# A change to a kernel

A Trainium2 kernel in raw Bass. Each change is traced through the code before it is run; then its result is given, and at the end why.

## The inputs

The reference program's inputs, by name, type and shape:

~~~text
L0_attn_x: float32 [4, 1024, 128]
L0_attn_qkv_w: float32 [384, 128]
L0_attn_proj_w: float32 [128, 128]
L0_attn_proj_b: float32 [128]
L0_attn_slopes: float32 [16]
L0_ffn_gate: float32 [8, 128]
L0_ffn_corr_bias: float32 [8]
L0_ffn_w1: float32 [8, 64, 64]
L0_ffn_w2: float32 [8, 64, 64]
L0_ffn_fc1_w: float32 [64, 128]
L0_ffn_fc2_w: float32 [128, 64]
L0_ffn_up_w: float32 [512, 128]
L0_ffn_down_w: float32 [128, 512]
~~~

## The kernel

This version passes the check below. Parts that the changes do not touch are left out, as marked.

~~~python
from contextlib import ExitStack
import numpy as np
import concourse.bass as bass
from concourse import mybir
F32 = mybir.dt.float32
BF16 = mybir.dt.bfloat16
ALU = mybir.AluOpType
ACT = mybir.ActivationFunctionType
AX = mybir.AxisListType
P = 128
BATCH, SEQ, DIM = 4, 1024, 128
HEADS = 16
HD = DIM // HEADS
HALF = HD // 2
EXPERTS, LATENT, INTER, SHARED = 8, 64, 64, 512
GROUPS = 2
PER_GROUP = EXPERTS // GROUPS
HIDDEN = SHARED + EXPERTS * INTER
HT = HIDDEN // P
ST = SHARED // P
CHUNK = 512
TILES = CHUNK // P
CHUNKS = BATCH * SEQ // CHUNK
HALVES = SEQ // CHUNK
GH = 4
HG = HEADS // GH
NGRP = BATCH * HG
KT = SEQ // P
PARTS = 3
VW = HD + 1
EPS = 1e-5
SCALE = HD ** -0.5
QK_ROWS = PARTS * PARTS * HD
SHIFT_ROW = QK_ROWS
PLAIN_K = SHIFT_ROW + PARTS
BIAS_ROW = 96
BIAS_ROWS = PARTS + KT * PARTS + PARTS
FULL_K = BIAS_ROW + BIAS_ROWS
SHIFT_LIMIT = 32.0
SLOTS = 3
PSTEPS = 4
FILL_FROM = 8
UNITS = KT * GH
ROUTE_STEPS = 15
class Chunk:
    def __init__(self, pair, k):
        self.pair, self.k = pair, k
        self.n = 2 * pair + k
        self.batch = pair + k // 2
        self.half = k % 2
        self.seen = self.batch + 1
        self.loads_ahead = not (isinstance(self.n, int) and self.n + 2 >= CHUNKS)
        self.at_least = self.n if isinstance(pair, int) else 2 + k
    def next(self, by=1):
        return Chunk(self.pair, self.k + by)
# ... lines 56 to 65 left out
def shape_constants():
# ... lines 67 to 73 left out
    block, r = pos // P, pos % P
# ... lines 75 to 84 left out
    for row in range(BIAS_ROWS):
        last = row >= BIAS_ROWS - PARTS
# ... lines 87 to 96 left out
def program(nc, io, consts, out):
    ctx = ExitStack()
    with ctx:
        def sb(name, shape, dt=F32):
            return ctx.enter_context(nc.sbuf_tensor(name, shape, dt))
        def sem(name):
            return ctx.enter_context(nc.semaphore(name))
        x1_dram = nc.dram_tensor("x1_scratch", [BATCH * SEQ, DIM], F32)
        part_dram = [nc.dram_tensor(f"{n}_parts", [PARTS, BATCH * DIM, SEQ], BF16) for n in "qk"]
        shift_dram = nc.dram_tensor("shift_parts", [PARTS, BATCH * HEADS, SEQ], BF16)
        v_dram = nc.dram_tensor("v_scratch", [NGRP, P, KT, GH * VW], F32)
        o_dram = nc.dram_tensor("o_scratch", [BATCH * HEADS, VW, SEQ], F32)
        x_tiles = io["L0_attn_x"].rearrange("b (h t p) c -> (b h) p t c", p=P, t=TILES)
        x1_tiles = x1_dram[:, :].rearrange("(n t p) c -> n p t c", p=P, t=TILES)
# ... lines 111 to 113 left out
        shift_group = shift_dram[:, :, :].rearrange("a (g j) t -> g a j t", j=GH)
        shift_heads = shift_dram[:, :, :].rearrange("a (b h) t -> a h b t", b=BATCH)
        shift_rows = shift_dram[:, :, :].rearrange("a (g j) (q r) -> g (j q) a r", j=GH, r=P)
        v_chunk = v_dram[:, :, :, :].rearrange("(b g) p (h k) c -> b h p g (k c)", b=BATCH, h=HALVES)
# ... lines 118 to 125 stand in the diff
        earlier = sb("earlier", [P, EXPERTS, EXPERTS])
        corr = sb("corr", [P, EXPERTS])
        proj_bias = sb("proj_bias", [P, DIM])
        w_in = sb("w_in", [P, HIDDEN])
        w_out = sb("w_out", [P, HT, DIM])
# ... lines 131 to 133 left out
        proj_t = sb("proj_t", [P, DIM])
        headsum = sb("headsum", [P, HEADS], BF16)
        norm_max = sb("norm_max", [HEADS, 2, CHUNKS])
        bound_ok = sb("bound_ok", [1, 1], mybir.dt.int32)
        head_scale = sb("head_scale", [P, BATCH * HEADS, 3])
# ... lines 139 to 146 stand in the diff
            raw_up = tmp("raw_up", [P, ST, DIM])
            raw_w1 = tmp("raw_w1", [P, 4, LATENT])
            raw_w2 = tmp("raw_w2", [LATENT, EXPERTS, INTER])
# ... lines 150 to 154 left out
            raw_proj = tmp("raw_proj", [P, DIM])
# ... lines 156 to 165 left out
            bank = [own.enter_context(nc.psum_tensor(f"prep{i}", [P, CHUNK], F32)) for i in range(8)]
            prep_mm, prep_cp, prep_v = sem("prep_mm"), sem("prep_cp"), sem("prep_v")
            slopes = io["L0_attn_slopes"].rearrange("(a h) -> a h", a=1)
            br = slice(BIAS_ROW, FULL_K)
            loads = [
# ... lines 171 to 175 left out
                (raw_fc2[:, :], io["L0_ffn_fc2_w"]),
                (raw_down[:, :], io["L0_ffn_down_w"]),
# ... lines 178 to 183 stand in the diff
                (slope8[:, :].rearrange("p (b h) -> p b h", b=BATCH), slopes.unsqueeze(1).broadcast_to([P, BATCH, HEADS])),
                (diag[:, :, :], consts["diag"]),
                (headsum_f32[:, :], consts["headsum"]),
                (bias_f32[br, :, :], consts["biasrows"]),
                (bias_sel[br, :], consts["biassel"]),
            ]
            @block.sync
# ... lines 191 to 196 stand in the diff
                tr = nc.tensor.transpose
                for t in range(4):
                    tr(bank[0][:, t * P:(t + 1) * P], raw_up[:, t, :], ident[:, :])
                    tr(bank[1][0:LATENT, t * P:(t + 1) * P], raw_w1[:, t, :], ident[:, :])
# ... lines 201 to 207 stand in the diff
                pe.wait_ge(prep_cp, 1)
                nc.tensor.matmul(bank[5][:, :], raw_fc1[:, :], w1_t[:, :], start=True, stop=True)
                for t in range(4):
                    last = nc.tensor.matmul(bank[6][:, t * P:(t + 1) * P],
                                            raw_w2[:, 2 * t:2 * t + 2, :].rearrange("l e i -> l (e i)"),
                                            fc2_t[:, :], start=True, stop=True)
                last.then_inc(prep_mm, 1)
            @block.vector
            def _(dve):
                v = nc.vector
# ... lines 218 to 233 stand in the diff
                dve.wait_ge(prep_v, 1)
                v.tensor_copy(part_hi[:, :], slope8[:, :]).then_inc(prep_v, 1)
# ... lines 236 to 242 left out
                v.tensor_copy(head_scale[:, :, 0], slope8[:, :]).then_inc(prep_v, 1)
                dve.wait_ge(prep_v, 6)
                done = 6
                for side in range(2):
# ... lines 247 to 249 left out
                    for i, part in enumerate((part_mid, part_low)):
                        done += 1
                        dve.wait_ge(prep_v, done)
                        dst = (rest1, head_scale[:, :, 1 + side])[i]
                        src = (rest2, rest1)[i]
# ... lines 255 to 268 left out
def token_pass(nc, sem, number, env):
    first = number == 1
    ident, earlier, corr = env["ident"], env["earlier"], env["corr"]
    w_in, w_out, gate_t = env["w_in"], env["w_out"], env["gate_t"]
    headsum = env["headsum"]
    qkv_t, rot_t, proj_t, proj_bias = env["qkv_t"], env["rot_t"], env["proj_t"], env["proj_bias"]
    RT = HT - ST
    with ExitStack() as own:
        def sb(name, shape, dt=F32):
            return own.enter_context(nc.sbuf_tensor(f"p{number}_{name}", shape, dt))
        def ps(name, shape):
            return own.enter_context(nc.psum_tensor(f"p{number}_{name}", shape, F32))
        def s(name):
            return sem(f"p{number}_{name}")
# ... lines 283 to 319 left out
        x_loaded = [s("x_loaded0"), s("x_loaded1")]
        half_set = s("half_set")
        rstd_ready = [s("rstd_ready"), s("rstd2_ready")]
        norm_step, norm_ready, turned, xt_ready = s("norm_step"), s("norm_ready"), s("turned"), s("xt_ready")
# ... lines 324 to 327 left out
        sq_pool, sq_act = s("squared_by_pool"), s("squared_by_act")
        ffn_made, res_ready, res_stored = s("ffn_made"), s("res_ready"), s("res_stored")
# ... lines 330 to 375 stand in the diff
                sp.wait_ge(v_ready, c.n + 1)
                for g in range(HG):
                    sp.dma_start(env["v_chunk"][c.batch, c.half][:, g], v_ext[:, g].rearrange("p t c -> p (t c)")
                                 ).then_inc(v_stored, 16)
                for side in range(2):
                    sp.wait_ge(parts_ready[side], c.n + 1)
                    sp.dma_start(env["part_chunk"][side][c.batch, c.half], parts[:, side]
# ... lines 383 to 401 stand in the diff
                    load(c.next(2))
                if first and c.at_least >= 1:
                    store_qkv(c.next(-1))
                sp.wait_ge(res_ready, c.n + 1)
                sp.dma_start((env["x1_tiles"] if first else env["out_tiles"])[c.n], res[:, :, :]
                             ).then_inc(res_stored, 16)
                if first and not end and c.loads_ahead:
                    load_residual(c.next(2))
            def tail(c):
                if first:
                    store_qkv(c)
                    sp.wait_ge(v_stored, 16 * HG * CHUNKS)
                    for side in range(2):
                        sp.wait_ge(parts_stored[side], 16 * CHUNKS)
# ... lines 416 to 418 left out
        def _(pe):
# ... lines 420 to 493 left out
            def norms(c):
                pe.wait_ge(squares_ready, c.n + 1)
                pe.wait_ge(v_ready, c.n + 1)
                pe.wait_ge(turn_ready, 4 * c.n + 4)
                for side in range(2):
                    last = nc.tensor.matmul(ps_q[0:HEADS, side, :], headsum[:, :], squares[:, side, :],
# ... lines 500 to 506 stand in the diff
                gate(Chunk(0, 0))
                turn_gate(Chunk(0, 0))
            def body(c, end):
# ... lines 510 to 537 left out
        def _(act):
            def copy(dst, src):
                return nc.scalar.activation(dst, src, ACT.Copy)
# ... lines 541 to 620 left out
            def lead():
                take_xt(Chunk(0, 0))
                take_logits(Chunk(0, 0))
                exp_logits(Chunk(0, 0))
            def tail(c):
# ... lines 626 to 631 stand in the diff
        def _(pool):
            def power(c, which, step):
                pool.wait_ge(step, 4 * c.n + 4)
                nc.gpsimd.tensor_tensor(rstd[:, which, :], veps[:, which, :], minus_half[:, :],
                                        ALU.pow).then_inc(rstd_ready[which], 1)
            def square(c, m):
# ... lines 638 to 640 left out
                nc.gpsimd.tensor_tensor(hid[:, m, :], relu[:, m, :], relu[:, m, :], ALU.mult).then_inc(sq_pool, 1)
            def k_side(c):
                pool.wait_ge(turn_ready, 4 * c.n + 4)
                nc.gpsimd.tensor_tensor(roped[:, 1, :], turn_a[:, 1, :], turn_b[:, 1, :], ALU.add).then_inc(k_sum, 1)
# ... lines 645 to 650 left out
            def square_qk(c):
                pool.wait_ge(rope_step, 4 * c.n + 1)
                pool.wait_ge(k_sum, c.n + 1)
                if c.at_least >= 1:
                    pool.wait_ge(norms_made, c.n)
                nc.gpsimd.tensor_tensor(squares[:, :, :], roped[:, :, :], roped[:, :, :],
                                        ALU.mult).then_inc(squares_ready, 1)
# ... lines 658 to 675 left out
                        power(c.next(2), 0, norm_step)
                    power(c, 1, norm2_step)
# ... lines 678 to 684 stand in the diff
            v = nc.vector
            def moments(src, which, step, n):
# ... lines 687 to 689 left out
                last.then_inc(step, 1)
                dve.wait_ge(step, at + 1)
# ... lines 692 to 694 left out
                v.tensor_tensor(var_n[:, which, :], stats[:, which, :, 2], stats[:, which, :, 5],
                                ALU.add).then_inc(step, 1)
                dve.wait_ge(step, at + 2)
                v.tensor_scalar(mean[:, which, :], mean2[:, which, :], 0.5, None, ALU.mult)
                v.tensor_tensor(apart2[:, which, :], apart[:, which, :], apart[:, which, :], ALU.mult)
                v.tensor_scalar(var_in[:, which, :], var_n[:, which, :], 1.0 / DIM, EPS, ALU.mult,
                                ALU.add).then_inc(step, 1)
                dve.wait_ge(step, at + 3)
                v.scalar_tensor_tensor(out=veps[:, which, :], in0=apart2[:, which, :], scalar=0.25,
                                       in1=var_in[:, which, :], op0=ALU.mult, op1=ALU.add).then_inc(step, 1)
            def centre(src, dst, which, n, t):
                if t == 0:
                    dve.wait_ge(rstd_ready[which], n + 1)
# ... lines 708 to 714 stand in the diff
                v.tensor_tensor(o_norm[:, :], o_in[:, c.half, :], rden[:, c.half, :], ALU.mult).then_inc(o_ready, 1)
                v.tensor_tensor(x_biased[:, :, :], x_in[:, c.half],
                                proj_bias[:, :].unsqueeze(1).broadcast_to([P, TILES, DIM]),
# ... lines 718 to 726 left out
            def norm(c):
# ... lines 728 to 731 left out
                src = x_ln[:, c.half] if first else x[:, c.half]
# ... lines 733 to 799 left out
            def scale(c, m):
# ... lines 801 to 816 left out
            def rotary(c):
# ... lines 818 to 829 left out
                dve.wait_ge(rope_step, 4 * c.n + 1)
                if c.at_least >= 1:
                    dve.wait_ge(parts_stored[0], 16 * c.n)
                v.tensor_copy(parts[:, 0, 0, :], roped[:, 0, :]).then_inc(rope_step, 1)
                dve.wait_ge(rope_step, 4 * c.n + 2)
                v.tensor_tensor(left[:, 0, :], roped[:, 0, :], parts[:, 0, 0, :], ALU.subtract).then_inc(rope_step, 1)
                dve.wait_ge(rope_step, 4 * c.n + 3)
                v.tensor_copy(parts[:, 0, 1, :], left[:, 0, :]).then_inc(rope_step, 1)
                dve.wait_ge(rope_step, 4 * c.n + 4)
                v.tensor_tensor(parts[:, 0, 2, :], left[:, 0, :], parts[:, 0, 1, :],
                                ALU.subtract).then_inc(parts_ready[0], 1)
            def largest_norms(c):
                dve.wait_ge(norms_made, c.n + 1)
# ... lines 843 to 852 stand in the diff
                if first:
# ... lines 854 to 859 stand in the diff
            def body(c, end):
                if not first and not end:
# ... lines 862 to 879 left out
            def tail(c):
                if first:
                    largest_norms(c.next(-1))
                    for t in range(TILES):
                        norm2(c, t)
# ... lines 885 to 890 stand in the diff
            at = HD * (PARTS * a + b)
# ... lines 892 to 911 stand in the diff
        product = sb("product", [HEADS, BATCH])
        both = sb("both", [HEADS, 2, BATCH])
        bound = sb("bound", [HEADS, BATCH])
        half = sb("half", [HEADS, BATCH])
        within = sb("within", [HEADS, BATCH])
        all_within = sb("all_within", [HEADS, 1])
        minus = sb("minus", [HEADS, BATCH])
# ... lines 919 to 928 stand in the diff
        def _(pool):
            nc.gpsimd.memset(half[:, :], 0.5).then_inc(half_set, 1)
            pool.wait_ge(half_set, 1)
            pool.wait_ge(step, 2)
            nc.gpsimd.tensor_tensor(bound[:, :], product[:, :], half[:, :], ALU.pow).then_inc(rooted, 1)
        @block.tensor
        def _(pe):
            pe.wait_ge(judged, 1)
            nc.tensor.transpose(ps[0:1, 0:HEADS], all_within[:, :], ident[0:HEADS, 0:HEADS]).then_inc(turned, 1)
# ... lines 938 to 944 stand in the diff
            v.tensor_tensor(product[:, :], both[:, 0, :], both[:, 1, :], ALU.mult).then_inc(step, 1)
            dve.wait_ge(rooted, 1)
            v.tensor_scalar(within[:, :], bound[:, :], SHIFT_LIMIT, None, ALU.is_le).then_inc(step, 1)
            dve.wait_ge(step, 3)
            v.tensor_reduce(all_within[:, :], within[:, :], AX.X, ALU.min).then_inc(judged, 1)
            v.tensor_scalar(minus[:, :], bound[:, :], -1.0, None, ALU.mult).then_inc(step, 1)
            dve.wait_ge(step, 4)
            v.tensor_copy(hi[:, :], minus[:, :]).then_inc(step, 1)
            dve.wait_ge(step, 5)
            v.tensor_copy(part[:, 0, :], hi[:, :])
            v.tensor_tensor(left[:, :], minus[:, :], hi[:, :], ALU.subtract).then_inc(step, 1)
            dve.wait_ge(step, 6)
            v.tensor_copy(mid[:, :], left[:, :]).then_inc(step, 1)
            dve.wait_ge(step, 7)
            v.tensor_copy(part[:, 1, :], mid[:, :])
            v.tensor_tensor(part[:, 2, :], left[:, :], mid[:, :], ALU.subtract).then_inc(step, 1)
            dve.wait_ge(step, 8)
            for a in range(PARTS):
                for b in range(BATCH):
                    last = v.tensor_scalar(shift[:, a, b, :], zeros[:, :], part[:, a, b:b + 1], None, ALU.add)
# ... lines 965 to 976 stand in the diff
        def sb(name, shape, dt=F32):
# ... lines 978 to 984 stand in the diff
        rest = sb("rest", [UNITS, P])
# ... lines 986 to 999 stand in the diff
                    load_parts(sp, env, g + 1, q_op, k_op, loaded)
                    sp.wait_ge(shift_ready, g + 1)
                    sp.dma_start(env["shift_rows"][g], shift[:, :, :]).then_inc(shift_stored, 16)
# ... lines 1003 to 1012 stand in the diff
                with pe.Fori(0, NGRP) as g:
                    pe.wait_ge(loaded, 16 * PART_LOADS * (g + 1))
                    pe.wait_ge(bias_set, g + 1)
                    for j in range(GH):
                        for qt in range(KT):
                            u = KT * j + qt
                            pe.wait_ge(reduced, UNITS * g + u + 1)
                            for lo, hi, behind in pieces(qt * P):
                                rows = FULL_K if behind else PLAIN_K
                                last = nc.tensor.matmul(scores[:, u % 2, lo:hi], q_op[0:rows, j, qt * P:(qt + 1) * P],
                                                        k_op[0:rows, j, lo:hi], start=True, stop=True)
                            last.then_inc(scores_made, 1)
                    pe.wait_ge(reduced, UNITS * (g + 1) + 2)
                    nc.tensor.transpose(ps_t[0:UNITS, 0:P], largest[:, :], ident[:, :]).then_inc(turned, 1)
        @block.vector
# ... lines 1028 to 1039 stand in the diff
                            u = KT * j + qt
                            dve.wait_ge(scores_made, UNITS * g + u + 1)
                            block_at = scores[:, u % 2, qt * P:(qt + 1) * P]
                            v.scalar_tensor_tensor(out=block_at, in0=diag[:, 1, :],
                                                   scalar=now[:, par, j, 0:1], in1=block_at,
                                                   op0=ALU.mult, op1=ALU.add).then_inc(diag_added, 1)
# ... lines 1046 to 1049 left out
                    dve.wait_ge(turned, g + 1)
                    v.tensor_scalar(largest_t[:, :], ps_t[0:UNITS, 0:P], -1.0, None, ALU.mult).then_inc(part_step, 1)
# ... lines 1052 to 1058 left out
                    v.tensor_copy(shift[:, 1, :], rest[:, :]).then_inc(part_step, 1)
                    dve.wait_ge(part_step, 4 * g + 4)
                    v.tensor_tensor(shift[:, 2, :], rest[:, :], shift[:, 1, :], ALU.subtract).then_inc(shift_ready, 1)
# ... lines 1062 to 1067 left out
def attention(nc, sem, env):
    diag, head_scale = env["diag"], env["head_scale"]
    with ExitStack() as own:
        def sb(name, shape, dt=F32):
# ... lines 1072 to 1087 stand in the diff
        o_ready, o_stored = s("o_ready"), s("o_stored")
        block = own.enter_context(nc.Block())
        def in_groups(eng, body):
            body(0, 0, 0, False)
            with eng.Fori(0, NGRP // 2 - 1) as pair:
                body(2 * pair + 1, 1, pair, False)
                body(2 * pair + 2, 0, pair + 1, False)
# ... lines 1095 to 1113 stand in the diff
                    sp.wait_ge(scores_made, UNITS * (g + 1))
                    load(g + 2, par)
# ... lines 1116 to 1137 stand in the diff
                    rows = PLAIN_K if ahead else FULL_K
                    last = nc.tensor.matmul(scores[:, u % SLOTS, lo:hi], k_op[par][0:rows, j, kt * P:(kt + 1) * P],
                                            q_op[par][0:rows, j, lo:hi], start=True, stop=True)
                last.then_inc(scores_made, 1)
            def weigh(g, par, seen, kt, half):
                if half == 0:
                    pe.wait_ge(slots_free, SLOTS + UNITS * g + GH * (kt + 1))
                    if kt == 0:
                        pe.wait_ge(v_loaded[par], 16 * (seen + 1))
                if kt == 0:
                    pe.wait_ge(o_ready, 2 * g + 1 + half)
# ... lines 1149 to 1171 left out
        def _(dve):
            v = nc.vector
            def take_scales(g, par):
                v.tensor_copy(now[:, par], head_scale[:, bass.ds(GH * g, GH), :]).then_inc(now_set, 1)
            def read_acc(g):
                dve.wait_ge(steps_free, KT * (g + 1) + PSTEPS)
                dve.wait_ge(o_stored, 16 * GH * g + 1)
                v.tensor_copy(o_out[:, 0:CHUNK], acc[:, 0:CHUNK]).then_inc(o_ready, 1)
                v.tensor_copy(o_out[:, CHUNK:SEQ], acc[:, CHUNK:SEQ]).then_inc(o_ready, 1)
            def body(g, par, seen, end):
                for u in range(UNITS):
                    kt, j = divmod(u, GH)
                    if u == GH + 2 and (not isinstance(g, int) or g > 0):
                        read_acc(g - 1)
                    dve.wait_ge(scores_made, UNITS * g + u + 1)
                    block_at = scores[:, u % SLOTS, kt * P:(kt + 1) * P]
                    v.scalar_tensor_tensor(out=block_at, in0=diag[:, 0, :], scalar=now[:, par, j, 0:1],
# ... lines 1189 to 1206 stand in the diff
        def _(act):
            with act.Fori(0, NGRP) as g:
                for u in range(UNITS):
                    kt, j = divmod(u, GH)
                    if j == 0:
                        act.wait_ge(steps_free, KT * g + kt + 1)
                    act.wait_ge(diag_added, UNITS * g + u + 1)
                    nc.scalar.activation(weights[:, kt % PSTEPS, j, :], scores[:, u % SLOTS, :],
                                         ACT.Exp).then_inc(slots_free, 1)
# ... lines 1216 to 1218 left out
def kernel(**inputs):
# ... lines 1220 to 1222 left out
    arrays, io, consts = {}, {}, {}
    for name in _INS:
        a = np.ascontiguousarray(inputs[name])
        arrays[f"in_{name}_dram"] = a
        io[name] = nc.dram_tensor(f"in_{name}_dram", a.shape, mybir.dt.from_np(a.dtype), kind="ExternalInput").ap()
    for name, a in shape_constants().items():
        arrays[f"const_{name}"] = a
        consts[name] = nc.dram_tensor(f"const_{name}", a.shape, mybir.dt.from_np(a.dtype), kind="ExternalInput").ap()
# ... lines 1231 to 1234 left out
~~~

## The check

Each version is built for the chip and then run in the instruction-level simulator with its race detector on. The run must end, and the outputs must be finite and agree with the reference within bounds. A version can fail by a data race, a semaphore race, a deadlock, NaN or inf, wrong values, a read of memory that it has not written, or a refusal by the build. The simulator fills memory that was never written with NaN and refuses most reads of bytes that still belong to an earlier tile.

## Change 1, to the kernel above

~~~diff
--- before.py
+++ after.py
@@ -118,8 +118,8 @@
         v_group = v_dram[:, :, :, :]
         o_group = o_dram[:, :, :].rearrange("(g j) r t -> g j r t", j=GH)
         rden_dram = nc.dram_tensor("rden_scratch", [BATCH * HEADS, SEQ], F32)
-        den_half = o_dram[:, :, :].rearrange("n r (h t) -> h n r t", h=HALVES)[:, :, HD, :]
-        rden_half = rden_dram[:, :].rearrange("n (h t) -> h n t", h=HALVES)
+        den_batch = o_dram[:, :, :].rearrange("(b j) r (e t) -> b j e r t", b=BATCH, t=P)[:, :, :, HD, :]
+        rden_batch = rden_dram[:, :].rearrange("(b j) (e t) -> b j e t", b=BATCH, t=P)
         rden_chunk = rden_dram[:, :].rearrange("(b j) (h t) -> b h j t", b=BATCH, h=HALVES)
         o_chunk = o_dram[:, :, :].rearrange("(b j) r (h t) -> b h j r t", b=BATCH, h=HALVES)
         ident = sb("ident", [P, P])
@@ -139,8 +139,23 @@
         diag = sb("diag", [P, 2, P])
         bias_rows = sb("bias_rows", [P, 2, SEQ], BF16)
         bias_sel = sb("bias_sel", [P, 8])
+        x_ln = sb("x_ln", [P, 2, TILES, DIM])
+        rope = sb("rope", [P, 4, SEQ])
+        q_op = [sb(f"q_op{i}", [P, GH, SEQ], BF16) for i in range(2)]
+        k_op = [sb(f"k_op{i}", [P, GH, SEQ], BF16) for i in range(2)]
+        zeros = sb("zeros", [HEADS, SEQ], BF16)
+        x_in = sb("x_in", [P, 2, TILES, DIM])
+        o_in = sb("o_in", [P, 2, CHUNK])
+        rden = sb("rden", [P, 2, CHUNK])
+        den_all = sb("den_all", [P, BATCH, P])
+        den_rec = sb("den_rec", [P, BATCH, P])
+        ln_loaded, rope_loaded = [sem("ln_loaded0"), sem("ln_loaded1")], sem("rope_loaded")
+        qk_loaded = [sem("qk_loaded0"), sem("qk_loaded1")]
+        in_loaded = [sem("in_loaded0"), sem("in_loaded1")]
+        den_loaded, den_turned, den_stored = sem("den_loaded"), sem("den_turned"), sem("den_stored")
+        shift_stored = sem("shift_stored")
         w_ready = sem("w_ready")
-        c_loaded = sem("c_loaded")
+        c_loaded, t_loaded = sem("c_loaded"), sem("t_loaded")
         with nc.Block() as block, ExitStack() as own:
             def tmp(name, shape, dt=F32):
                 return own.enter_context(nc.sbuf_tensor(name, shape, dt))
@@ -178,6 +193,8 @@
                 (raw_gate[:, :], io["L0_ffn_gate"]),
                 (raw_qkv[:, :, :], io["L0_attn_qkv_w"].rearrange("(s p) c -> p s c", p=P)),
                 (raw_proj[:, :], io["L0_attn_proj_w"]),
+            ]
+            table_loads = [
                 (earlier[:, :, :], consts["earlier"].rearrange("p (a b) -> p a b", a=EXPERTS)),
                 (corr[:, :], io["L0_ffn_corr_bias"].rearrange("(a h) -> a h", a=1).broadcast_to([P, EXPERTS])),
                 (proj_bias[:, :], io["L0_attn_proj_b"].rearrange("(a h) -> a h", a=1).broadcast_to([P, DIM])),
@@ -191,6 +208,25 @@
             def _(sp):
                 for dst, src in loads:
                     sp.dma_start(dst, src).then_inc(c_loaded, 16)
+                for dst, src in table_loads:
+                    sp.dma_start(dst, src).then_inc(t_loaded, 16)
+                for n in range(2):
+                    sp.dma_start(x_ln[:, n], x_tiles[n]).then_inc(ln_loaded[n], 16)
+                sp.dma_start(rope[:, :, :], consts["rope"]).then_inc(rope_loaded, 16)
+            @block.gpsimd
+            def _(pool):
+                for i in range(2):
+                    nc.gpsimd.memset(q_op[i][64:BIAS_ROW], 0.0)
+                    nc.gpsimd.memset(k_op[i][64:BIAS_ROW], 1.0)
+                nc.gpsimd.memset(zeros[:, :], 0.0)
+            @block.scalar
+            def _(act):
+                act.wait_ge(prep_mm, 1)
+                def copy(dst, src):
+                    return nc.scalar.activation(dst, src, ACT.Copy)
+                copy(w_in[:, 0:SHARED], bank[0][:, :])
+                copy(w_out[:, 0:ST, :], bank[2][:, :].rearrange("p (t n) -> p t n", n=DIM))
+                copy(proj_t[:, :], bank[7][:, 0:P]).then_inc(w_ready, 1)
             @block.tensor
             def _(pe):
                 pe.wait_ge(c_loaded, 16 * len(loads))
@@ -201,7 +237,7 @@
                     tr(bank[2][:, t * P:(t + 1) * P], raw_down[:, t * P:(t + 1) * P], ident[:, :])
                 tr(bank[3][0:LATENT, 0:P], raw_fc2[:, :], ident[:, :])
                 tr(bank[3][:, P:P + EXPERTS], raw_gate[:, :], ident[0:EXPERTS, 0:EXPERTS])
-                tr(bank[3][:, 2 * P:3 * P], raw_proj[:, :], ident[:, :])
+                tr(bank[7][:, 0:P], raw_proj[:, :], ident[:, :])
                 for s in range(3):
                     last = tr(bank[4][:, s * P:(s + 1) * P], raw_qkv[:, s, :], ident[:, :])
                 last.then_inc(prep_mm, 1)
@@ -218,16 +254,14 @@
                 dve.wait_ge(prep_mm, 1)
                 v.tensor_copy(w1_t[:, :], bank[1][0:LATENT, :])
                 v.tensor_copy(fc2_t[:, :], bank[3][0:LATENT, 0:P]).then_inc(prep_cp, 1)
-                v.tensor_copy(w_in[:, 0:SHARED], bank[0][:, :])
-                v.tensor_copy(w_out[:, 0:ST, :], bank[2][:, :].rearrange("p (t n) -> p t n", n=DIM))
                 v.memset(gate_t[:, EXPERTS:P], 0.0)
                 v.tensor_copy(gate_t[:, 0:EXPERTS], bank[3][:, P:P + EXPERTS])
-                v.tensor_copy(proj_t[:, :], bank[3][:, 2 * P:3 * P])
                 v.tensor_copy(qkv_t[:, :, :], bank[4][:, 0:3 * P].rearrange("p (s n) -> p s n", n=DIM))
                 src = bank[4][:, 0:2 * P].rearrange("p (s d) -> p s d", d=HD)
                 dst = rot_t[:, :, :].rearrange("p s (h d) -> p (s h) d", d=HD)
                 v.tensor_scalar(dst[:, :, 0:HALF], src[:, :, HALF:HD], -1.0, None, ALU.mult)
                 v.tensor_copy(dst[:, :, HALF:HD], src[:, :, 0:HALF])
+                dve.wait_ge(t_loaded, 16 * len(table_loads))
                 v.tensor_copy(bias_rows[br, :, :], bias_f32[br, :, :])
                 v.tensor_copy(headsum[:, :], headsum_f32[:, :])
                 v.tensor_scalar(slope8[:, :], slope8[:, :], 8.0, None, ALU.mult).then_inc(prep_v, 1)
@@ -330,46 +364,35 @@
         if first:
             xn2 = sb("xn2", [P, TILES, DIM])
             xn2_t = sb("xn2_t", [P, CHUNK])
-            rope = sb("rope", [P, 4, SEQ])
+            x_ln, ln_loaded, rope, rope_loaded = env["x_ln"], env["ln_loaded"], env["rope"], env["rope_loaded"]
             turn_a = sb("turn_a", [P, 2, CHUNK])
             turn_b = sb("turn_b", [P, 2, CHUNK])
             roped = sb("roped", [P, 2, CHUNK])
             left = sb("left", [P, 2, CHUNK])
-            x_ln = sb("x_ln", [P, 2, TILES, DIM])
             squares = sb("squares", [P, 2, CHUNK], BF16)
             parts = sb("parts", [P, 2, PARTS, CHUNK], BF16)
             v_ext = sb("v_ext", [P, HG, TILES, GH * VW])
-            rope_loaded, ones_set = s("rope_loaded"), s("ones_set")
+            ones_set = s("ones_set")
             norm2_step, norm2_ready, turned2, xt2_ready = s("norm2_step"), s("norm2_ready"), s("turned2"), s("xt2_ready")
             squares_ready, norms_made, norms_read = s("squares_ready"), s("norms_made"), s("norms_read")
             qk_made, turn_ready, rope_step = s("qk_made"), s("turn_ready"), s("rope_step")
             v_made, v_ready, v_stored = s("v_made"), s("v_ready"), s("v_stored")
-            ln_loaded = [s("ln_loaded0"), s("ln_loaded1")]
             k_sum, k_hi, k_rest, k_mid = s("k_sum"), s("k_hi"), s("k_rest"), s("k_mid")
             parts_ready, parts_stored = [s("q_parts"), s("k_parts")], [s("q_stored"), s("k_stored")]
         else:
-            x_in = sb("x_in", [P, 2, TILES, DIM])
+            x_in, o_in, rden, in_loaded = env["x_in"], env["o_in"], env["rden"], env["in_loaded"]
             x_biased = sb("x_biased", [P, TILES, DIM])
-            o_in = sb("o_in", [P, 2, CHUNK])
-            den_all = sb("den_all", [P, CHUNK])
-            den_rec = sb("den_rec", [P, CHUNK])
-            rden = sb("rden", [P, 2, CHUNK])
             o_norm = sb("o_norm", [P, CHUNK])
-            den_loaded, den_turned, den_stored = s("den_loaded"), s("den_turned"), s("den_stored")
             merged = s("merged")
             merge_step, o_ready, proj_made = s("merge_step"), s("o_ready"), s("proj_made")
         block = own.enter_context(nc.Block())
         @block.sync
         def _(sp):
             def load(c):
-                half = c.half
-                if first:
-                    sp.dma_start(x_ln[:, half], env["x_tiles"][c.n]).then_inc(ln_loaded[half], 16)
+                if first:
+                    sp.dma_start(x_ln[:, c.half], env["x_tiles"][c.n]).then_inc(ln_loaded[c.half], 16)
                 else:
-                    sp.dma_start(x_in[:, half], env["x1_tiles"][c.n]).then_inc(x_loaded[half], 16)
-                    sp.dma_start(o_in[:, half], env["o_chunk"][c.batch, half][:, 0:HD, :]).then_inc(x_loaded[half], 16)
-                    sp.dma_start(rden[:, half], env["rden_chunk"][c.batch, half].unsqueeze(1)
-                                 .broadcast_to([HEADS, HD, CHUNK])).then_inc(x_loaded[half], 16)
+                    load_merge(sp, env, c)
             def load_residual(c):
                 sp.dma_start(x[:, c.half], env["x_tiles"][c.n]).then_inc(x_loaded[c.half], 16)
             def store_qkv(c):
@@ -383,19 +406,12 @@
                                  ).then_inc(parts_stored[side], 16)
             def lead():
                 if first:
-                    sp.dma_start(rope[:, :, :], env["consts"]["rope"]).then_inc(rope_loaded, 16)
-                else:
-                    for h in range(HALVES):
-                        sp.dma_start(den_all[64 * h:64 * h + 64, :], env["den_half"][h]).then_inc(den_loaded, 16)
-                    sp.wait_ge(den_turned, 1)
-                    for h in range(HALVES):
-                        sp.dma_start(env["rden_half"][h], den_rec[64 * h:64 * h + 64, :]).then_inc(den_stored, 16)
-                    sp.wait_ge(den_stored, 16 * HALVES)
-                load(Chunk(0, 0))
-                load(Chunk(0, 1))
-                if first:
                     load_residual(Chunk(0, 0))
                     load_residual(Chunk(0, 1))
+                else:
+                    load_sums(sp, env, BATCH - 1)
+                    store_reciprocals(sp, env, BATCH - 1)
+                    sp.wait_ge(env["den_stored"], 16 * BATCH)
             def body(c, end):
                 if not end and c.loads_ahead:
                     sp.wait_ge(norm_ready if first else merged, c.n + 1)
@@ -500,7 +516,7 @@
                                             start=True, stop=True)
                 last.then_inc(norms_made, 1)
             def lead():
-                pe.wait_ge(env["w_ready"], 1)
+                pe.wait_ge(env["w_ready"], 2)
                 if not first:
                     project(Chunk(0, 0))
                 turn(Chunk(0, 0))
@@ -626,6 +642,10 @@
                 if first:
                     take_xt2(c)
                     take_v(c)
+                    act.wait_ge(rope_step, 4 * c.n + 1)
+                    act.wait_ge(k_sum, c.n + 1)
+                    act.wait_ge(norms_made, c.n)
+                    nc.scalar.activation(squares[:, :, :], roped[:, :, :], ACT.Square).then_inc(squares_ready, 1)
                     k_parts(c)
             in_chunks(act, lead, body, tail)
         @block.gpsimd
@@ -678,7 +698,6 @@
             def tail(c):
                 if first:
                     k_side(c)
-                    square_qk(c)
             in_chunks(pool, lead, body, tail)
         @block.vector
         def _(dve):
@@ -708,7 +727,7 @@
                 return v.tensor_scalar(dst[:, t, :], src[:, t, :], mean[:, which, t:t + 1],
                                        rstd[:, which, t:t + 1], ALU.subtract, ALU.mult)
             def normalise_o(c):
-                dve.wait_ge(x_loaded[c.half], 48 * c.seen)
+                dve.wait_ge(in_loaded[c.half], 48 * c.seen)
                 if c.at_least >= 1:
                     dve.wait_ge(proj_made, c.n)
                     dve.wait_ge(merge_step, c.n)
@@ -843,10 +862,8 @@
                 v.tensor_reduce(env["norm_max"][:, :, bass.ds(c.n, 1)].rearrange("h s c -> h (s c)"), ps_q[0:HEADS, :, :],
                                 AX.X, ALU.max).then_inc(norms_read, 1)
             def lead():
-                dve.wait_ge(env["w_ready"], 1)
+                dve.wait_ge(env["w_ready"], 2)
                 if not first:
-                    dve.wait_ge(den_loaded, 16 * HALVES)
-                    v.reciprocal(den_rec[:, :], den_all[:, :]).then_inc(den_turned, 1)
                     normalise_o(Chunk(0, 0))
                     merge(Chunk(0, 0))
                 norm(Chunk(0, 0))
@@ -854,6 +871,7 @@
                     norm(Chunk(0, 1))
                 else:
                     normalise_o(Chunk(0, 1))
+                    reciprocals(nc, dve, env, BATCH - 1)
                 route(Chunk(0, 0))
                 if first:
                     dve.wait_ge(rope_loaded, 16)
@@ -885,6 +903,20 @@
                     rotary(c)
                     largest_norms(c)
             in_chunks(dve, lead, body, tail)
+def load_merge(sp, env, c):
+    half, loaded = c.half, env["in_loaded"][c.half]
+    sp.dma_start(env["x_in"][:, half], env["x1_tiles"][c.n]).then_inc(loaded, 16)
+    sp.dma_start(env["o_in"][:, half], env["o_chunk"][c.batch, half][:, 0:HD, :]).then_inc(loaded, 16)
+    sp.dma_start(env["rden"][:, half], env["rden_chunk"][c.batch, half].unsqueeze(1)
+                 .broadcast_to([HEADS, HD, CHUNK])).then_inc(loaded, 16)
+def load_sums(sp, env, batch):
+    sp.dma_start(env["den_all"][:, batch], env["den_batch"][batch]).then_inc(env["den_loaded"], 16)
+def reciprocals(nc, dve, env, batch):
+    dve.wait_ge(env["den_loaded"], 16 * (batch + 1))
+    nc.vector.reciprocal(env["den_rec"][:, batch], env["den_all"][:, batch]).then_inc(env["den_turned"], 1)
+def store_reciprocals(sp, env, batch):
+    sp.wait_ge(env["den_turned"], batch + 1)
+    sp.dma_start(env["rden_batch"][batch], env["den_rec"][:, batch]).then_inc(env["den_stored"], 16)
 def load_parts(sp, env, group, q_op, k_op, loaded):
     for a in range(PARTS):
         for b in range(PARTS):
@@ -892,20 +924,24 @@
             sp.dma_start(q_op[at:at + HD], env["part_group"][0][group, b]).then_inc(loaded, 16)
             sp.dma_start(k_op[at:at + HD], env["part_group"][1][group, a]).then_inc(loaded, 16)
 PART_LOADS = 2 * PARTS * PARTS
-def fill_bias_row(nc, env, now, ops, n):
+def on_vector(nc):
+    return lambda out, in_, factor: nc.vector.tensor_scalar(out, in_, factor, None, ALU.mult)
+def on_scalar(nc):
+    return lambda out, in_, factor: nc.scalar.activation(out, in_, ACT.Copy, scale=factor)
+def fill_bias_row(multiply, env, now, ops, n):
     br = slice(BIAS_ROW, FULL_K)
     j, side = divmod(n, 2)
-    return nc.vector.tensor_scalar(ops[side][br, j, :], env["bias_rows"][br, side, :],
-                                   now[br, j, 1 + side:2 + side], None, ALU.mult)
-def fill_bias_rows(nc, env, now, ops):
+    return multiply(ops[side][br, j, :], env["bias_rows"][br, side, :], now[br, j, 1 + side:2 + side])
+def fill_bias_rows(multiply, env, now, ops):
     for n in range(2 * GH):
-        last = fill_bias_row(nc, env, now, ops, n)
+        last = fill_bias_row(multiply, env, now, ops, n)
     return last
 def pieces(limit):
     cuts = sorted({0, CHUNK, SEQ, limit})
     return [(lo, hi, hi <= limit) for lo, hi in zip(cuts, cuts[1:])]
 def bound_shift(nc, sem, env):
     norm_max, bound_ok, ident = env["norm_max"], env["bound_ok"], env["ident"]
+    head_scale, zeros = env["head_scale"], env["zeros"]
     with ExitStack() as own:
         def sb(name, shape, dt=F32):
             return own.enter_context(nc.sbuf_tensor(f"bs_{name}", shape, dt))
@@ -919,10 +955,9 @@
         left = sb("left", [HEADS, BATCH])
         hi, mid = sb("hi", [HEADS, BATCH], BF16), sb("mid", [HEADS, BATCH], BF16)
         part = sb("part", [HEADS, PARTS, BATCH])
-        zeros = sb("zeros", [HEADS, SEQ], BF16)
         shift = sb("shift", [HEADS, PARTS, BATCH, SEQ], BF16)
         ps = own.enter_context(nc.psum_tensor("bs_ps", [P, CHUNK], F32))
-        step, rooted, turned, stored = sem("bs_step"), sem("bs_rooted"), sem("bs_turned"), sem("bs_stored")
+        step, rooted, turned = sem("bs_step"), sem("bs_rooted"), sem("bs_turned")
         half_set, ready, judged = sem("bs_half_set"), sem("bs_ready"), sem("bs_judged")
         block = own.enter_context(nc.Block())
         @block.gpsimd
@@ -938,7 +973,6 @@
         @block.vector
         def _(dve):
             v = nc.vector
-            v.memset(zeros[:, :], 0.0)
             v.tensor_reduce(both[:, :, :], norm_max[:, :, :].rearrange("h s (b c) -> h s b c", c=HALVES),
                             AX.X, ALU.max).then_inc(step, 1)
             dve.wait_ge(step, 1)
@@ -965,12 +999,15 @@
             last.then_inc(ready, 1)
             dve.wait_ge(turned, 1)
             v.tensor_reduce(bound_ok[:, :], ps[0:1, 0:HEADS], AX.X, ALU.min).then_inc(step, 1)
+        @block.scalar
+        def _(act):
+            fill_bias_rows(on_scalar(nc), env, head_scale, (env["q_op"][0], env["k_op"][0]))
         @block.sync
         def _(sp):
+            load_parts(sp, env, 0, env["q_op"][0], env["k_op"][0], env["qk_loaded"][0])
             sp.wait_ge(ready, 1)
             for a in range(PARTS):
-                sp.dma_start(env["shift_heads"][a], shift[:, a]).then_inc(stored, 16)
-            sp.wait_ge(stored, 16 * PARTS)
+                sp.dma_start(env["shift_heads"][a], shift[:, a]).then_inc(env["shift_stored"], 16)
 def exact_maxima(nc, sem, env):
     ident, diag, head_scale, bound_ok = env["ident"], env["diag"], env["head_scale"], env["bound_ok"]
     with ExitStack() as own:
@@ -978,7 +1015,7 @@
             return own.enter_context(nc.sbuf_tensor(f"mx_{name}", shape, dt))
         def s(name):
             return sem(f"mx_{name}")
-        q_op, k_op = sb("q_op", [P, GH, SEQ], BF16), sb("k_op", [P, GH, SEQ], BF16)
+        q_op, k_op = env["q_op"][1], env["k_op"][1]
         now = sb("now", [P, 2, GH, 3])
         largest = sb("largest", [P, UNITS])
         largest_t = sb("largest_t", [UNITS, P])
@@ -986,14 +1023,14 @@
         shift = sb("shift", [UNITS, PARTS, P], BF16)
         scores = own.enter_context(nc.psum_tensor("mx_scores", [P, 2, SEQ], F32))
         ps_t = own.enter_context(nc.psum_tensor("mx_ps_t", [P, CHUNK], F32))
-        loaded, rows_set, now_set, bias_set = s("loaded"), s("rows_set"), s("now_set"), s("bias_set")
+        loaded, now_set, bias_set = s("loaded"), s("now_set"), s("bias_set")
         scores_made, diag_added, reduced = s("scores_made"), s("diag_added"), s("reduced")
         turned, part_step, shift_ready, shift_stored = s("turned"), s("part_step"), s("shift_ready"), s("shift_stored")
         block = own.enter_context(nc.Block())
         @block.sync
         def _(sp):
             with sp.If(sp.value_load(bound_ok[0:1, 0:1], min_val=0, max_val=1) == 0):
-                sp.wait_ge(rows_set, 1)
+                sp.wait_ge(env["shift_stored"], 16 * PARTS)
                 load_parts(sp, env, 0, q_op, k_op, loaded)
                 with sp.Fori(0, NGRP - 1) as g:
                     sp.wait_ge(scores_made, UNITS * (g + 1))
@@ -1003,10 +1040,6 @@
                 sp.wait_ge(shift_ready, NGRP)
                 sp.dma_start(env["shift_rows"][NGRP - 1], shift[:, :, :]).then_inc(shift_stored, 16)
                 sp.wait_ge(shift_stored, 16 * NGRP)
-        @block.gpsimd
-        def _(pool):
-            nc.gpsimd.memset(q_op[64:BIAS_ROW], 0.0)
-            nc.gpsimd.memset(k_op[64:BIAS_ROW], 1.0).then_inc(rows_set, 1)
         @block.tensor
         def _(pe):
             with pe.If(pe.value_load(bound_ok[0:1, 0:1], min_val=0, max_val=1) == 0):
@@ -1028,12 +1061,11 @@
         def _(dve):
             with dve.If(dve.value_load(bound_ok[0:1, 0:1], min_val=0, max_val=1) == 0):
                 v = nc.vector
-                dve.wait_ge(rows_set, 1)
                 v.memset(largest[:, :], 0.0).then_inc(reduced, 2)
                 def fill(g, par):
                     v.tensor_copy(now[:, par], head_scale[:, bass.ds(GH * g, GH), :]).then_inc(now_set, 1)
                     dve.wait_ge(now_set, g + 1)
-                    fill_bias_rows(nc, env, now[:, par], (q_op, k_op)).then_inc(bias_set, 1)
+                    fill_bias_rows(on_vector(nc), env, now[:, par], (q_op, k_op)).then_inc(bias_set, 1)
                 def group(g, par, end):
                     for j in range(GH):
                         for qt in range(KT):
@@ -1072,16 +1104,16 @@
             return own.enter_context(nc.sbuf_tensor(f"at_{name}", shape, dt))
         def s(name):
             return sem(f"at_{name}")
-        q_op = [sb(f"q_op{i}", [P, GH, SEQ], BF16) for i in range(2)]
-        k_op = [sb(f"k_op{i}", [P, GH, SEQ], BF16) for i in range(2)]
+        q_op, k_op = env["q_op"], env["k_op"]
         now = sb("now", [P, 2, GH, 3])
         v_op = [sb(f"v_op{i}", [P, KT, GH * VW]) for i in range(2)]
         weights = sb("weights", [P, PSTEPS, GH, SEQ])
         o_out = sb("o_out", [P, SEQ])
+        start = sb("start", [1, 3])
         scores = own.enter_context(nc.psum_tensor("at_scores", [P, SLOTS, SEQ], F32))
         acc = own.enter_context(nc.psum_tensor("at_acc", [P, SEQ], F32))
-        qk_loaded, v_loaded = [s("qk_loaded0"), s("qk_loaded1")], [s("v_loaded0"), s("v_loaded1")]
-        rows_set, now_set, bias_set = s("rows_set"), s("now_set"), s("bias_set")
+        qk_loaded, v_loaded = env["qk_loaded"], [s("v_loaded0"), s("v_loaded1")]
+        now_set, bias_set = s("now_set"), s("bias_set")
         scores_made, diag_added = s("scores_made"), s("diag_added")
         slots_free = s("slots_free")
         steps_free = s("steps_free")
@@ -1095,19 +1127,22 @@
             body(NGRP - 1, 1, NGRP // 2 - 1, True)
         @block.sync
         def _(sp):
+            def load_shift(g, par):
+                sp.dma_start(q_op[par][SHIFT_ROW:PLAIN_K], env["shift_group"][g]).then_inc(qk_loaded[par], 16)
             def load(g, par):
                 load_parts(sp, env, g, q_op[par], k_op[par], qk_loaded[par])
-                sp.dma_start(q_op[par][SHIFT_ROW:PLAIN_K], env["shift_group"][g]).then_inc(qk_loaded[par], 16)
+                load_shift(g, par)
             def load_v(g, par):
                 sp.dma_start(v_op[par][:, :, :], env["v_group"][g]).then_inc(v_loaded[par], 16)
             def store(g):
                 sp.wait_ge(o_ready, 2 * g + 4)
                 for j in range(GH):
                     sp.dma_start(env["o_group"][g, j], o_out[32 * j:32 * j + VW, :]).then_inc(o_stored, 16)
-            sp.wait_ge(rows_set, 1)
-            for g in range(2):
-                load(g, g)
-                load_v(g, g)
+            sp.wait_ge(env["shift_stored"], 16 * PARTS)
+            load_shift(0, 0)
+            load_v(0, 0)
+            load(1, 1)
+            load_v(1, 1)
             with sp.Fori(0, NGRP // 2 - 1) as pair:
                 for par in range(2):
                     g = 2 * pair + par
@@ -1116,22 +1151,29 @@
                     sp.wait_ge(steps_free, KT * (g + 1) + PSTEPS)
                     load_v(g + 2, par)
                     store(g)
-            for par in range(2):
-                store(NGRP - 2 + par)
+            for b in range(BATCH - 1):
+                load_sums(sp, env, b)
+            store(NGRP - 2)
+            for b in range(BATCH - 1):
+                store_reciprocals(sp, env, b)
+            sp.wait_ge(env["den_stored"], 16 * (BATCH - 1))
+            load_merge(sp, env, Chunk(0, 0))
+            load_merge(sp, env, Chunk(0, 1))
+            store(NGRP - 1)
             sp.wait_ge(o_stored, 16 * GH * NGRP + 1)
         @block.gpsimd
         def _(pool):
-            nc.gpsimd.memset(q_op[0][64:BIAS_ROW], 0.0).then_inc(slots_free, SLOTS)
-            nc.gpsimd.memset(q_op[1][64:BIAS_ROW], 0.0).then_inc(steps_free, PSTEPS)
-            nc.gpsimd.memset(k_op[0][64:BIAS_ROW], 1.0).then_inc(o_stored, 1)
-            nc.gpsimd.memset(k_op[1][64:BIAS_ROW], 1.0).then_inc(rows_set, 1)
+            nc.gpsimd.memset(start[:, 0:1], 0.0).then_inc(slots_free, SLOTS)
+            nc.gpsimd.memset(start[:, 1:2], 0.0).then_inc(steps_free, PSTEPS)
+            nc.gpsimd.memset(start[:, 2:3], 0.0).then_inc(o_stored, 1)
         @block.tensor
         def _(pe):
             def score(g, par, seen, u):
                 kt, j = divmod(u, GH)
                 if u == 0:
                     pe.wait_ge(qk_loaded[par], 16 * (PART_LOADS + 1) * (seen + 1))
-                    pe.wait_ge(bias_set, g + 1)
+                    if not (isinstance(g, int) and g == 0):
+                        pe.wait_ge(bias_set, g)
                 before = {0: 2, 1: 3, 2: 1}.get(u, u + 1)
                 pe.wait_ge(slots_free, UNITS * g + before)
                 for lo, hi, ahead in pieces((kt + 1) * P):
@@ -1189,18 +1231,18 @@
                                            in1=block_at, op0=ALU.mult, op1=ALU.add).then_inc(diag_added, 1)
                     if u == FILL_FROM - 1 and not end:
                         take_scales(g + 1, 1 - par)
+                    if end and u % FILL_FROM == FILL_FROM - 1 and u // FILL_FROM < BATCH - 1:
+                        reciprocals(nc, dve, env, u // FILL_FROM)
                     n = (u - FILL_FROM) // 2
                     if u >= FILL_FROM and u % 2 == 0 and n < 2 * GH and not end:
                         if n == 0:
                             dve.wait_ge(now_set, g + 2)
-                        row = fill_bias_row(nc, env, now[:, 1 - par], (q_op[1 - par], k_op[1 - par]), n)
+                        row = fill_bias_row(on_vector(nc), env, now[:, 1 - par], (q_op[1 - par], k_op[1 - par]), n)
                         if n == 2 * GH - 1:
                             row.then_inc(bias_set, 1)
             v.memset(acc[:, :], 0.0).then_inc(o_ready, 2)
             take_scales(0, 0)
-            dve.wait_ge(rows_set, 1)
             dve.wait_ge(now_set, 1)
-            fill_bias_rows(nc, env, now[:, 0], (q_op[0], k_op[0])).then_inc(bias_set, 1)
             in_groups(dve, body)
             read_acc(NGRP - 1)
         @block.scalar
~~~

### Trace

1. Hunks in order.
- DRAM views: `den_half`/`rden_half` become `den_batch`/`rden_batch`, [4,16,8,128].
- Persistent SBUF: `x_ln`, `rope`, `q_op`, `k_op`, `zeros`, `x_in`, `o_in`, `rden`, `den_all`, `den_rec`, with semaphores.
- Prep: loads split into `c_loaded` and `t_loaded`; early `x_ln` and `rope` loads; Pool memsets; Act copies; proj moves to bank 7.
- Token pass: tiles from `env`; leads rewritten; `w_ready` wait becomes 2; last `squares` moves to Act; `in_loaded`.
- New helpers `load_merge`, `load_sums`, `reciprocals`, `store_reciprocals`; fill helpers take `multiply`.
- `bound_shift`: Act fills group 0's bias rows, group 0's parts load, final DMA wait removed.
- `exact_maxima`: uses index 1 of `q_op`/`k_op`; `rows_set` goes.
- Attention: `start` tile, new load order, `bias_set` counts, sums and reciprocals in the last group.

2. Prep. Does a consumer outrun the split loads? PE transposes only `raw_*` and `ident`, after all of `c_loaded`. DVE touches `bias_f32`, `headsum_f32` and `slope8` after `dve.wait_ge(t_loaded, 16 * len(table_loads))`. Act reads banks 0, 2 and 7 after `prep_mm` 1; DVE reads 1, 3 and 4; PE then writes 5 and 6. Proj left bank 3, so Act and DVE share no bank. The Act copies add one `w_ready`, so with the DVE one the new count of 2 fits, though the DVE increment stands in left-out lines.

3. Early loads. `ln_loaded[n]` receives 16 for each of chunks 0 and 1, as the old lead gave, and `rope_loaded` 16. Each has its own semaphore and persistent tile. The pass-1 lead keeps only the residuals, so no load is doubled.

4. Last `squares`, c.n = 7. Act waits `rope_step` 29, `k_sum` 8, `norms_made` 7. Can Act's increment of `squares_ready` stand in for one of Pool's seven? `norms_made` 7 implies PE passed `squares_ready` 7, so Act's comes eighth. The same wait frees `squares` from PE's read. Act has issued `take_v` before it, so PE's `v_ready` wait is not blocked.

5. Operand rows. HD is 8, so QK rows are 0–71, shift rows 72–74, bias rows 96–125. The prep memsets write 64–95; the loads later overwrite 64–71 and, on q, 72–74. Rows 75–95 keep 0 against 1. `exact_maxima` at index 1 still finds zeros in 72–74. Group 0's bias rows come from `fill_bias_rows(on_scalar(nc), env, head_scale, ...)`: `head_scale[br, j, ...]` for j 0–3 is group 0. The Trainium skill lets ACTIVATE take a per-partition scale pointer, and the operands are SBUF from partition 96, so the instruction is legal.

6. Counts in attention. Group 0 gets 18 part loads in `bound_shift` and one `load_shift`: 19 × 16 = 304, which `16 * (PART_LOADS + 1) * (seen + 1)` asks. Group g needs g fills of `bias_set`: the first trip waits none, g = 1 waits 1, g = 15 waits 15, and fills for groups 1–15 give 15. `now_set` is unaltered.

7. `bound_shift` no longer waits for its three shift DMAs, and its `shift` tile is released. Who writes those bytes next? In attention, `v_op` loads follow `sp.wait_ge(env["shift_stored"], 16 * PARTS)`; `weights` follow exp, diag, scores and `qk_loaded[0]` at 304, which includes `load_shift` after that wait. In `exact_maxima` DVE's `largest` memset has no such wait. `now` takes 96 bytes and `largest` the next 128, while the old tiles before `shift` sum to 196 bytes unpadded and 384 if padded to 32. Whether they overlap rests on allocator padding and on the branch being taken; it remains only possible.

8. Sums from DRAM. Have groups 0–11 landed when `load_sums(0..2)` issues? The loop's last trip stores g = 13 after `o_ready` 30, so `read_acc(13)` ran, and it waited `o_stored` 64 × 13 + 1 = 833. Groups 0–12 had landed, covering batches 0–2. `load_sums(3)` in pass 2 follows the full `o_stored` wait. The RAW through DRAM closes.

9. Deadlock in the last group? SP issues the three loads, then `store(14)` waits `o_ready` 32, which `read_acc(14)` gives at u = 6 of group 15. `reciprocals` then run at u = 7, 15 and 23, and SP waits `den_turned` 1, 2 and 3. DVE's `read_acc(15)` needs `o_stored` 961, from `store(14)`, already issued. No cycle.

10. `den_loaded`. SP runs `for b in range(BATCH - 1): load_sums(sp, env, b)` with no wait between, so three DMAs, each `.then_inc(env["den_loaded"], 16)`, are in flight on one semaphore. DVE at u = 7 does `dve.wait_ge(env["den_loaded"], 16 * (batch + 1))` with batch 0, value 16, and reads `den_all[:, 0]`. Must those 16 be batch 0's? The DMA page of the Trainium skill says the increment is sixteen separate engine increments, completion is not FIFO per issuing engine, and with two DMAs in flight on one semaphore such a wait can pass before the earlier one has landed.
For instance, 12 increments from batch 0 and 4 from batch 1 meet 16 while part of `den_all[:, 0]` is still old. The same holds at 32 with batch 2 in flight; only 48 is exact. Does another wait order them? At u = 7 DVE has passed only scores and `o_stored` waits, none following a `load_sums`. The question stays open, and is the fault. The old code waited only for the full `16 * HALVES`.

11. Remaining semaphores. `den_stored` is waited at 48 after three stores and at 64 after the fourth, both full totals. `in_loaded[half]` gets three DMAs and is waited at 48. In pass 2 `load_sums(3)` is alone in flight, as DVE passed 48 earlier. These close.

12. Weighing. Step 7's overlap depends on layout and branch. Step 10's waits at 16 and 32 can be met by increments of different DMAs on the unconditional path. The forecast is a semaphore race on `den_loaded`, reported in the last attention group.

Verdict before the run: it fails with a semaphore race (chance of passing: 12 in 100).

### Result

The version failed with a semaphore race.

~~~text
SemaphoreRace: DVE (I-5517) waits for semaphore $107 den_loaded >= 16, which can be met by SP (I-4084) (incremented it to 16) and also by SP (I-4086) (incremented it to 48): on hardware the wait may pass after either.
~~~

## Trying a fix

Step 10 found it: SP I-4084 and I-4086 are the first and third `load_sums` DMAs (16, 48), and DVE I-5517 is batch 0's `den_loaded >= 16`. One repair is to wait for a total with nothing else in flight: 48 for batches 0 to 2, 64 for batch 3, costing no further semaphore.

~~~diff
--- before.py
+++ after.py
@@ -913,5 +913,5 @@
     sp.dma_start(env["den_all"][:, batch], env["den_batch"][batch]).then_inc(env["den_loaded"], 16)
 def reciprocals(nc, dve, env, batch):
-    dve.wait_ge(env["den_loaded"], 16 * (batch + 1))
+    dve.wait_ge(env["den_loaded"], 16 * max(batch + 1, BATCH - 1))
     nc.vector.reciprocal(env["den_rec"][:, batch], env["den_all"][:, batch]).then_inc(env["den_turned"], 1)
 def store_reciprocals(sp, env, batch):
~~~

48 needs all three DMAs whole, and SP issues them before `store(NGRP - 2)`, so DVE cannot deadlock on it at u = 7. Batch 3's load comes after SP passed `den_turned` 3, hence after those waits, and 64 is again a full total. No tile or semaphore is added. What remains is a second fault hidden later, in the last attention group or pass 2, or in step 7's released `shift` tile; the printed orderings argue against each. Chance of passing: 86 in 100.

The patched version passed the check.

The run confirms that the race on `den_loaded` is gone and that no second fault shows; the patched version was not run on a chip. It cures the fault and gives up an overlap: batch 0's reciprocals now wait for batches 1 and 2. One semaphore per batch in `load_sums` and `reciprocals` would keep it. "The printed orderings argue against each" is false of `shift`: the `largest` memset waits for no shift DMA.

## Why change 1 failed

The deciding rule comes from the Trainium skill's DMA page: a DMA's 16 arrives as separate increments, and two DMAs in flight on one semaphore can fill each other's count. The older code was protected by waiting for its full `16 * HALVES`.

A chip could be harmed too: DVE could take reciprocals of sums that have not landed. The page reports stale reads measured on trn2; this kernel was not run on a chip.

The trace in hindsight. The trace's forecast was right, and step 10 decided it.

One supporting claim there is false: "DVE has passed only scores and `o_stored` waits". `read_acc(14)` also waits `steps_free` for 8 × 15 + 4 = 124, and earlier groups wait `now_set`. No printed increment of either follows a `load_sums`, so the finding stands.

Step 2 rested on a left-out `w_ready` increment, and step 4 partly on left-out token-pass lines. The patched version's pass bears out both in simulation. Step 7's possible overlap of `shift` with `largest` is also in the patched version; its branch may not have been taken, so the doubt stays open.

To carry over. When a change issues several DMAs on one semaphore without waits between them, check that each consumer waits for the total of all those that may be in flight at its wait, or give each DMA its own semaphore, since a partial count does not identify which DMA has landed. An increment beyond the count is safe when it is ordered after the wait or after the increments that the wait counted.
